# A change to a kernel

A Trainium2 kernel in raw Bass. Each change is traced through the code before it is run; then its result is given, and at the end why.

## The inputs

From the reference program:

~~~python
kernel_name = 'mk_hybrid_d1_jaxref_r4_0a09bd'
~~~

The reference program's inputs, by name, type and shape:

~~~text
L0_attn_a_sequence: float32 [1, 4096, 256]
L0_attn_a_A: float32 [256, 16]
L0_attn_a_W_B: float32 [16, 256]
L0_attn_a_b_B: float32 [16]
L0_attn_a_W_C: float32 [16, 256]
L0_attn_a_b_C: float32 [16]
L0_attn_a_W_Delta: float32 [1, 256]
L0_attn_a_b_Delta: float32 [1]
L0_attn_a_bias_Delta: float32 [1]
L0_attn_b_Wq: float32 [256, 256]
L0_attn_b_bq: float32 [256]
L0_attn_b_Wk: float32 [256, 256]
L0_attn_b_bk: float32 [256]
L0_attn_b_Wv: float32 [256, 256]
L0_attn_b_bv: float32 [256]
L0_attn_b_Wo: float32 [256, 256]
L0_attn_b_bo: float32 [256]
L0_ffn_theta: float32 [256, 256]
L0_ffn_phi: float32 [256, 256]
L0_ffn_theta_noise: float32 [256, 256]
L0_ffn_phi_noise: float32 [256, 256]
~~~

## The kernel

This version passes the check below. Parts that the changes do not touch are left out, as marked.

~~~python
from contextlib import ExitStack
import numpy as np
import concourse.bass as bass
from concourse import mybir
F32 = mybir.dt.float32
BF16 = mybir.dt.bfloat16
ACT = mybir.ActivationFunctionType
ALU = mybir.AluOpType
AXX = mybir.AxisListType.X
P = 128
S = 4096
D = 256
DH = D // P
NT = S // P
TPC = 4
CH = TPC * P
NC = S // CH
NS = 16
CPT = P // NS
NJ = D // CPT
NJH = NJ // DH
SC = 1024
NSC = S // SC
TPS = SC // P
H = 16
# ... lines 26 to 48 stand in the diff
ROUND = 1.5 * 2 ** 23
PI_IN = 3.1415925
class Chain:
    def __init__(self, eng, done, base=0):
        self.eng, self.done, self.base, self.n = eng, done, base, 0
    def link(self, ins):
        ins.then_inc(self.done, 1)
        self.n += 1
        self.eng.wait_ge(self.done, self.base + self.n)
class Mem:
    pass
def make_sems(nc, ctx, stage, names):
    return [ctx.enter_context(nc.semaphore(f"{stage}_{n}")) for n in names.split()]
def later(n):
    return not isinstance(n, int) or n > 0
def ends_apart(eng, n, body):
    body(0, True, False)
    with eng.Fori(1, n - 1) as i:
        body(i, False, False)
    body(n - 1, False, True)
def wait_apart(eng, sem, value, passed):
    eng.wait_ge(sem, value)
    eng.sem_inc(passed, 1)
def layer_stats(nc, mem, tile):
    return nc.vector.bn_stats(mem.six[:, tile, :], mem.x[:, tile, :])
def aggregate_stats(nc, mem, done):
    for t in range(NT):
        last = nc.vector.bn_aggr(mem.mv[:, t, :], mem.six[:, t, :])
    last.then_inc(done, 1)
def norm_and_project(nc, mem, io):
    with ExitStack() as ctx:
        def sb(name, shape, dt):
            return ctx.enter_context(nc.sbuf_tensor(name, shape, dt))
        NQ = NC // 2
        QTK = S // NQ
# ... lines 84 to 99 left out
        tp = ctx.enter_context(nc.psum_tensor("np_tp", [P, DH, CH], F32))
        pb = ctx.enter_context(nc.psum_tensor("np_proj", [P, 2, 3, CH], F32))
        (loaded, x_here, consts, pool_step, dve_step, stats_step, stats_done, std_ready, rstd_ready, xn_ready, t_ready,
         xnt_ready, hi_ready, rest_ready, mid_ready, lo_ready, proj_ready, proj_read, neg_ready, exp_ready, ln_ready,
         bias_ready, soft_added, passed, angles_loaded, angle_step) = make_sems(
            nc, ctx, "np", "loaded xhere consts poolstep dvestep statsstep stats std rstd xn t xnt hi rest mid lo proj "
            "projread neg exp ln bias softadded passed anglesloaded anglestep")
        x_loaded = make_sems(nc, ctx, "np", "x0 x1 x2 x3")
        with nc.Block() as block:
            @block.sync
            def _(sp):
# ... lines 111 to 117 left out
                for n, (w, e) in enumerate(((io.theta, io.theta_noise), (io.phi, io.phi_noise))):
# ... lines 119 to 124 left out
            def _(pool):
                steps = Chain(pool, pool_step)
                steps.link(nc.gpsimd.memset(mem.eps[:], EPS))
                steps.link(nc.gpsimd.memset(mem.ident[:], 0.0))
                steps.link(nc.gpsimd.affine_select(
                    out=mem.ident[:], in_=mem.ident[:], compare_op=ALU.not_equal, fill=1.0, base=0,
                    pattern=[[-1, P]], channel_multiplier=1))
                pool.sem_inc(consts, 1)
                steps.link(nc.gpsimd.memset(mask[:], 1.0))
                steps.link(nc.gpsimd.affine_select(out=mask[:], in_=mask[:], compare_op=ALU.is_ge, fill=0.0, base=0,
                                                   pattern=[[-NS, CPT]], channel_multiplier=1))
                steps.link(nc.gpsimd.affine_select(out=mask[:], in_=mask[:], compare_op=ALU.is_ge, fill=0.0,
                                                   base=NS - 1, pattern=[[NS, CPT]], channel_multiplier=-1))
                steps.link(nc.gpsimd.memset(mem.gather[:], 0.0))
                pool.sem_inc(consts, 1)
                def what_hi_leaves(i, b):
                    pool.wait_ge(hi_ready, i + 1)
                    if later(i - 1):
                        pool.wait_ge(lo_ready, i - 1)
                    nc.gpsimd.tensor_tensor(rest[:, b], xnt[:, b], mem.xp[:, 0, :, bass.ts(i, CH)],
                                            ALU.subtract).then_inc(rest_ready, 1)
                def quarter(p, first, last_quarter):
                    for b in range(2):
                        what_hi_leaves(2 * p + b, b)
                    if first:
                        steps.link(nc.gpsimd.tensor_copy(mem.ident_b[:], mem.ident[:]))
                        steps.link(nc.gpsimd.memset(mem.spread[:], 0.0))
                        v = mem.spread[:].rearrange("p j (a n) -> p j a n", n=NS)
                        steps.link(nc.gpsimd.affine_select(
                            out=v, in_=v, compare_op=ALU.not_equal, fill=1.0, base=0,
                            pattern=[[-CPT, NJH], [-1, CPT], [0, NS]], channel_multiplier=1))
                        steps.link(nc.gpsimd.memset(mem.carry[:], 0.0))
                ends_apart(pool, NQ, quarter)
            @block.vector
            def _(dve):
                def quarter_stats(q):
                    dve.wait_ge(x_here, q + 1)
                    if later(q):
# ... lines 163 to 166 left out
                    wait_apart(dve, stats_step, q + 1, passed)
                    if later(q):
                        wait_apart(dve, xn_ready, 2 * q, passed)
# ... lines 170 to 172 left out
                def reciprocals(q):
                    dve.wait_ge(std_ready, q + 1)
                    nc.vector.reciprocal(rstd[:], std[:]).then_inc(rstd_ready, 1)
                    wait_apart(dve, rstd_ready, q + 1, passed)
                def normalise(i, b):
                    if later(i - 1):
# ... lines 179 to 184 left out
                def low(i, b):
                    dve.wait_ge(mid_ready, i + 1)
                    nc.vector.tensor_tensor(mem.xp[:, 2, :, bass.ts(i, CH)], rest[:, b],
                                            mem.xp[:, 1, :, bass.ts(i, CH)], ALU.subtract).then_inc(lo_ready, 1)
                def minus_abs(q):
                    dve.wait_ge(proj_read, 2 * q + 2)
                    if later(q):
                        dve.wait_ge(soft_added, q)
                    z = mem.delta[:, bass.ts(q, QTK)]
                    nc.vector.scalar_tensor_tensor(soft[:], z, -1.0, z, ALU.mult, ALU.min).then_inc(neg_ready, 1)
                def softplus(q):
                    dve.wait_ge(ln_ready, q + 1)
                    z = mem.delta[:, bass.ts(q, QTK)]
                    nc.vector.scalar_tensor_tensor(z, z, 0.0, soft[:], ALU.max, ALU.add).then_inc(soft_added, 1)
                steps = Chain(dve, angle_step)
                def angles():
                    dve.wait_ge(angles_loaded, 64)
                    steps.link(nc.vector.tensor_tensor(ang, ang, noise[:], ALU.add))
                    steps.link(nc.vector.tensor_scalar(turns[:], ang, 1 / TWO_PI, None, ALU.mult))
                    steps.link(nc.vector.tensor_scalar(turns[:, :, 0, :], turns[:, :, 0, :], 0.25, None, ALU.add))
                    steps.link(nc.vector.tensor_scalar(turns[:], turns[:], ROUND, None, ALU.add))
                    steps.link(nc.vector.tensor_scalar(turns[:], turns[:], -ROUND, None, ALU.add))
                def in_range():
                    for c in (C1, C2, C3):
                        steps.link(nc.vector.scalar_tensor_tensor(ang, turns[:], -c, ang, ALU.mult, ALU.add))
                    steps.link(nc.vector.tensor_scalar(ang[:, :, 0, :], ang[:, :, 0, :], np.pi / 2, None, ALU.add))
                    steps.link(nc.vector.tensor_scalar(ang, ang, PI_IN, -PI_IN, ALU.min, ALU.max))
                def quarter(p, first, last_quarter):
                    if not last_quarter:
                        quarter_stats(p + 1)
                    if not first:
                        low(2 * p - 1, 1)
# ... lines 217 to 223 left out
                    low(2 * p, 0)
# ... lines 225 to 236 left out
                gather_steps.link(nc.vector.reciprocal(recip_a[:], mem.a_scale[:]))
                g = mem.gather[:].rearrange("p (g r) c -> p g r c", r=4)
                ra = recip_a[:].rearrange("p (g r) -> p g r", r=4)
                for r in range(4):
                    gather_steps.link(nc.vector.tensor_tensor(
# ... lines 242 to 245 left out
                low(NC - 1, 1)
# ... lines 247 to 249 left out
            def _(act):
# ... lines 251 to 253 left out
                def copy_turned(i, b):
                    act.wait_ge(t_ready, i + 1)
                    if later(i - 1):
                        act.wait_ge(proj_ready, i - 1)
                        act.wait_ge(rest_ready, i - 1)
                    nc.scalar.activation(xnt[:, b], tp[:], ACT.Copy).then_inc(xnt_ready, 1)
                def high(i, b):
                    act.wait_ge(xnt_ready, i + 1)
                    nc.scalar.activation(mem.xp[:, 0, :, bass.ts(i, CH)], xnt[:, b], ACT.Copy).then_inc(hi_ready, 1)
                def middle(i, b):
                    act.wait_ge(rest_ready, i + 1)
                    nc.scalar.activation(mem.xp[:, 1, :, bass.ts(i, CH)], rest[:, b], ACT.Copy).then_inc(mid_ready, 1)
                def outputs(i, b):
                    act.wait_ge(proj_ready, i + 1)
                    for n, dst in enumerate((mem.b_rep, mem.c_rep, mem.delta)):
                        last = nc.scalar.activation(dst[:, bass.ts(i, CH)], pb[:, b, n, :], ACT.Identity,
                                                    bias=bias[:, n:n + 1])
                    last.then_inc(proj_read, 1)
                def log_exp(q):
                    act.wait_ge(neg_ready, q + 1)
# ... lines 274 to 295 left out
                middle(NC - 1, 1)
                outputs(NC - 1, 1)
                log_exp(NQ - 1)
            @block.tensor
            def _(pe):
# ... lines 301 to 307 left out
                def quarter(p, first, last_quarter):
                    for b in range(2):
# ... lines 310 to 313 left out
                        if later(i - 1):
# ... lines 315 to 324 left out
def selective_scan(nc, mem):
    with ExitStack() as ctx:
        def sb(name, shape, dt):
            return ctx.enter_context(nc.sbuf_tensor(name, shape, dt))
# ... lines 329 to 331 left out
        st = sb("scan_state", [P, 2, SC], F32)
        hc = sb("scan_hc", [P, 2, SC], F32)
        ysb = sb("scan_y", [P, SC], F32)
        xr = ctx.enter_context(nc.psum_tensor("x_spread", [P, 2, SC], F32))
        yb = ctx.enter_context(nc.psum_tensor("y_sum", [P, SC], F32))
        ty = ctx.enter_context(nc.psum_tensor("y_tokens", [P, TPS, P], F32))
# ... lines 338 to 340 left out
        with nc.Block() as block:
# ... lines 342 to 383 left out
            def _(act):
                act.sem_inc(scan_done, 2)
                act.sem_inc(y_turned, 1)
                def copy_y(k):
                    act.wait_ge(y_done, k * NJH + 2)
                    act.wait_ge(y_turned, k)
                    nc.scalar.activation(ysb[:], yb[:], ACT.Copy).then_inc(y_copied, 1)
# ... lines 391 to 435 left out
            def _(pool):
# ... lines 437 to 439 left out
                def chunk(c, first, last_chunk):
                    for j in range(NJ):
                        n, b = c * NJ + j, j % 2
                        wait_apart(pool, scan_done, n + 3, pool_passed)
                        nc.gpsimd.tensor_copy(mem.carry[:, j:j + 1], st[:, b, SC - 1:SC]).then_inc(carry_saved, 1)
# ... lines 445 to 448 left out
def ffn(nc, mem, stage, out=None):
    with ExitStack() as ctx:
        def sb(name, shape):
            return ctx.enter_context(nc.sbuf_tensor(f"{stage}_{name}", shape, F32))
# ... lines 453 to 467 left out
        with nc.Block() as block:
            @block.scalar
            def _(act):
# ... lines 471 to 473 left out
                def copy_turned(u, b):
# ... lines 475 to 477 left out
                    nc.scalar.activation(xnt[:, b], tp[:, b], ACT.Copy).then_inc(xnt_ready, 1)
# ... lines 479 to 483 left out
                def pair(i, first, last_pair):
                    for b in range(2):
# ... lines 486 to 493 left out
                        if later(u - 1):
# ... lines 495 to 502 left out
            def _(dve):
                def unit_stats(u, b):
                    if later(u - 1):
# ... lines 506 to 510 left out
                    if later(u - 1):
# ... lines 512 to 515 left out
                def normalise(u, b):
# ... lines 517 to 519 left out
                    if later(u - 1):
# ... lines 521 to 526 left out
                def add_amp(u, b):
                    dve.wait_ge(amp_ready, u + 1)
                    xs = mem.x[:, bass.ts(u, UT), :]
# ... lines 530 to 557 left out
            def _(pe):
                def turn(u, b):
                    pe.wait_ge(xn_ready, u + 1)
                    if later(u - 1):
# ... lines 562 to 567 left out
                def pair(i, first, last_pair):
                    for b in range(2):
                        u = 2 * i + b
                        pe.wait_ge(xnt_ready, u + 1)
                        if later(u - 1):
# ... lines 573 to 582 left out
            if out is not None:
                @block.sync
                def _(sp):
                    ov = out.rearrange("a (t p) d -> (a p) t d", p=P)
                    with sp.Fori(0, NC) as i:
                        sp.wait_ge(x_ready, 2 * i + 2)
                        sp.dma_start(ov[:, bass.ts(i, TPC), :], mem.x[:, bass.ts(i, TPC), :]).then_inc(stored, 16)
                    sp.wait_ge(stored, 16 * NC)
def attention_project(nc, mem, io):
    with ExitStack() as ctx:
        def sb(name, shape, dt):
            return ctx.enter_context(nc.sbuf_tensor(name, shape, dt))
# ... lines 595 to 600 left out
        trig = sb("rope_trig", [P, 2, S], F32)
        xn = sb("ap_xn", [P, 2, TPC, D], F32)
        xnt = sb("ap_xnt", [P, 2, DH, CH], F32)
        std = sb("ap_std", [P, NT, 1], F32)
# ... lines 605 to 608 left out
        parts = sb("roped_parts", [P, NU, NPART, CH], BF16)
        tp = ctx.enter_context(nc.psum_tensor("ap_tp", [P, DH, CH], F32))
        vb = ctx.enter_context(nc.psum_tensor("ap_v", [P, TPC, D], F32))
        qb = ctx.enter_context(nc.psum_tensor("ap_qk", [P, NU, CH], F32))
        trig_loaded = make_sems(nc, ctx, "ap", "trig0 trig1 trig2 trig3")
        (loaded, trig_here, std_ready, rstd_ready, xn_ready, t_ready, xnt_ready, v_ready, v_read, qk_ready,
# ... lines 615 to 617 left out
        with nc.Block() as block:
            @block.sync
            def _(sp):
# ... lines 621 to 625 left out
                TQ = S // len(trig_loaded)
                for q, sem in enumerate(trig_loaded):
# ... lines 628 to 632 left out
                with sp.Fori(0, NC) as i:
                    for n in range(NU):
                        a, h = n // DH, n % DH
                        sp.wait_ge(lo_ready, i * NU + n + 1)
                        for s in range(2):
                            sp.dma_start(
                                mem.qk_parts[a, :, s, h * HP:(h + 1) * HP, bass.ts(i, CH)].rearrange("s p t -> p s t"),
                                parts[s * HP:(s + 1) * HP, n]).then_inc(stored[n], 16)
                for s in stored:
                    sp.wait_ge(s, 32 * NC)
            @block.scalar
            def _(act):
                act.wait_ge(stats_done, 1)
                nc.scalar.activation(std[:], mem.mv[:, :, 1:2], ACT.Sqrt, bias=mem.eps[:, 0:1]).then_inc(std_ready, 1)
                def copy_turned(i, b):
                    act.wait_ge(t_ready, i + 1)
                    if later(i - 1):
                        act.wait_ge(qk_ready, (i - 1) * NU)
                    nc.scalar.activation(xnt[:, b], tp[:], ACT.Copy).then_inc(xnt_ready, 1)
                def high(g, n):
                    act.wait_ge(roped_ready, g + 1)
                    if later(g - NU + 1):
                        act.wait_ge(stored[n], (g - n) * (32 // NU))
                    nc.scalar.activation(parts[:, n, 0], roped[:, n], ACT.Copy).then_inc(hi_ready, 1)
                def middle(g, n):
                    act.wait_ge(rest_ready, g + 1)
                    nc.scalar.activation(parts[:, n, 1], rest[:, n], ACT.Copy).then_inc(mid_ready, 1)
                def pair(p, first, last_pair):
                    for b in range(2):
                        i = 2 * p + b
                        for n in range(NU):
# ... lines 664 to 667 left out
                            if later(g - NU + 1):
                                act.wait_ge(terms, g - NU + 1)
                            nc.scalar.activation(swapped[0:HP, n], qb[HP:P, n], ACT.Copy)
                            nc.scalar.activation(swapped[HP:P, n], qb[0:HP, n], ACT.Copy).then_inc(swap_ready, 1)
                            if later(g):
                                high(g - 1, (n - 1) % NU)
                            if later(g - 1):
                                middle(g - 2, (n - 2) % NU)
                copy_turned(0, 0)
                ends_apart(act, NC // 2, pair)
                high(NC * NU - 1, NU - 1)
                middle(NC * NU - 2, NU - 2)
                middle(NC * NU - 1, NU - 1)
            @block.gpsimd
            def _(pool):
                def what_hi_leaves(g, n):
                    pool.wait_ge(hi_ready, g + 1)
                    if later(g - NU + 1):
# ... lines 686 to 688 left out
                def chunk(i, first, last_chunk):
                    for n in range(NU):
                        g = i * NU + n
                        pool.wait_ge(terms, g + 1)
                        if later(g - NU + 1):
# ... lines 694 to 696 left out
                        if later(g):
                            what_hi_leaves(g - 1, (n - 1) % NU)
                ends_apart(pool, NC, chunk)
                what_hi_leaves(NC * NU - 1, NU - 1)
            @block.vector
            def _(dve):
                def normalise(i, b):
                    if later(i - 1):
# ... lines 705 to 710 left out
                def low(g, n):
                    dve.wait_ge(mid_ready, g + 1)
                    nc.vector.tensor_tensor(parts[:, n, 2], rest[:, n], parts[:, n, 1], ALU.subtract).then_inc(lo_ready, 1)
                def pair(p, first, last_pair):
                    for b in range(2):
# ... lines 716 to 720 left out
                        dve.wait_ge(v_ready, i + 1)
# ... lines 722 to 724 left out
                        for n in range(NU):
                            a, h, g = n // DH, n % DH, i * NU + n
                            dve.wait_ge(swap_ready, g + 1)
                            if later(g - NU + 1):
                                dve.wait_ge(roped_ready, g - NU + 1)
                            nc.vector.scalar_tensor_tensor(term[:, n, 0], qb[:, n], b_qk[:, 0, a, h:h + 1],
                                                           trig[:, 0, bass.ts(i, CH)], ALU.add, ALU.mult)
                            nc.vector.scalar_tensor_tensor(term[:, n, 1], swapped[:, n], b_qk[:, 1, a, h:h + 1],
                                                           trig[:, 1, bass.ts(i, CH)], ALU.add,
                                                           ALU.mult).then_inc(terms, 1)
                            if later(g - 1):
                                low(g - 2, (n - 2) % NU)
# ... lines 737 to 743 left out
                ends_apart(dve, NC // 2, pair)
                low(NC * NU - 2, NU - 2)
                low(NC * NU - 1, NU - 1)
            @block.tensor
            def _(pe):
# ... lines 749 to 755 left out
                def pair(p, first, last_pair):
                    for b in range(2):
                        i = 2 * p + b
                        pe.wait_ge(xnt_ready, i + 1)
                        if later(i):
                            pe.wait_ge(v_read, i)
                        for k in range(TPC):
                            for h in range(DH):
                                last = nc.tensor.matmul(vb[:, k, :], xnt[:, b, h, k * P:(k + 1) * P], w_v[:, h, :],
                                                        start=(h == 0), stop=(h == DH - 1))
                        last.then_inc(v_ready, 1)
                        for n in range(NU):
                            a, half, g = n // DH, n % DH, i * NU + n
                            if later(g - NU + 1):
                                pe.wait_ge(terms, g - NU + 1)
                            for h in range(DH):
                                last = nc.tensor.matmul(qb[:, n, :], w_qk[:, a, h, half * P:(half + 1) * P],
                                                        xnt[:, b, h, :], start=(h == 0), stop=(h == DH - 1))
                            last.then_inc(qk_ready, 1)
                            if n == 0 and not (last_pair and b == 1):
                                turn(i + 1, 1 - b)
                turn(0, 0)
                pe.wait_ge(loaded, 80)
                ends_apart(pe, NC // 2, pair)
def attention(nc, mem):
    with ExitStack() as ctx:
        def sb(name, shape, dt):
# ... lines 783 to 792 stand in the diff
        neg_rest = sb("neg_rest", [P, QT], F32)
        neg_parts = sb("neg_parts", [P, NPART, NT], BF16)
# ... lines 795 to 826 stand in the diff
                body(2 * pair + 1, 1, False, False)
                body(2 * pair + 2, 0, False, False)
            body(H - 1, 1, False, True)
        with nc.Block() as block:
# ... lines 831 to 838 stand in the diff
                        sp.dma_start(mem.att_t[bass.ds(h * DK, DK), half * QH + j * CH:half * QH + (j + 1) * CH],
                                     acc_sb[32 * j:32 * j + DK, half, :]).then_inc(stored[half], 16)
                    sp.dma_start(mem.sums[bass.ds(h * NC + half * 4, 4), :],
                                 acc_sb[DK:DK + 97:32, half, :]).then_inc(stored[half], 16)
                def move_max(h, half, par):
                    sp.wait_ge(max_copied, 2 * h + half + 1)
                    for n in range(NPART):
                        sp.dma_start(q_rows[KR + n:KR + n + 1, par, half * QH:(half + 1) * QH]
                                     .rearrange("o (t q) -> o t q", q=P),
                                     max_rows[n * NT + half * QT:n * NT + (half + 1) * QT, :]).then_inc(max_moved, 16)
                def head(h, par, first, last):
                    if not last:
                        if first:
                            sp.wait_ge(max_ready, 2)
                        else:
                            sp.wait_ge(s_ready, h * (4 * STEPS))
                        load(h + 1, 1 - par)
                    if not first:
                        store(h - 1, 1)
                    move_max(h, 1, par)
# ... lines 859 to 865 stand in the diff
                for s in stored:
                    sp.wait_ge(s, 16 * 5 * H)
            @block.gpsimd
            def _(pool):
                nc.gpsimd.memset(v_ones[:], 1.0).then_inc(ones_set, 1)
                pool.wait_ge(ones_set, 1)
                nc.gpsimd.memset(k_rows[KR:P, :, :], 1.0).then_inc(ones_set, 1)
                pool.wait_ge(ones_set, 2)
                nc.gpsimd.memset(neg_parts[:], 0.0).then_inc(ones_set, 1)
                pool.wait_ge(ones_set, 3)
                def copy_v(h, par):
                    nc.gpsimd.tensor_copy(v_ones[:, par, :, 0:DK], mem.v[:, :, bass.ds(h * DK, DK)]).then_inc(v_ready, 1)
                copy_v(0, 0)
                copy_v(1, 1)
                with pool.Fori(0, (H - 2) // 2) as pair:
                    for par in range(2):
                        pool.wait_ge(pv_done, (2 * pair + par + 1) * STEPS)
# ... lines 883 to 909 stand in the diff
                    if last_head and half == 1:
                        return
# ... lines 912 to 934 stand in the diff
                        pe.wait_ge(v_ready, h + 1)
                    if kt == 0 and later(2 * h + half):
                        pe.wait_ge(acc_read, 2 * h + half)
                    pe.wait_ge(exp_done, h * (4 * STEPS) + 4 * t + 4)
                    for i in range(4):
                        last = nc.tensor.matmul(acc[32 * i:32 * i + VW, :], v_ones[:, par, kt, :],
                                                prob[:, t % PBUF, i * CH:(i + 1) * CH], start=(kt == 0),
                                                stop=(kt == NKT - 1), tile_position=(0, 32 * i))
                    last.then_inc(pv_done, 1)
# ... lines 944 to 970 stand in the diff
            def _(act):
                def copy_block(h, half):
                    act.wait_ge(pv_done, h * STEPS + (half + 1) * NKT)
                    if later(h):
                        act.wait_ge(stored[half], h * (16 * 5))
                    nc.scalar.activation(acc_sb[:, half, :], acc[:], ACT.Copy).then_inc(acc_read, 1)
                def head(h, par, first, last_head):
                    for t in range(STEPS):
                        if not (first and t < PBUF):
                            act.wait_ge(pv_done, h * STEPS + t - PBUF + 1)
                        for j in range(4):
                            n = 4 * t + j
                            act.wait_ge(s_ready, h * (4 * STEPS) + n + 1)
                            nc.scalar.activation(prob[:, t % PBUF, j * CH:(j + 1) * CH], sc[:, n % SB, :], ACT.Exp,
                                                 scale=SCALE).then_inc(exp_done, 1)
                        if t == 0 and not first:
# ... lines 987 to 1026 stand in the diff
                    nc.vector.tensor_tensor(neg_parts[:, 2, cols], neg_rest[:], neg_parts[:, 1, cols],
                                            ALU.subtract).then_inc(neg_ready, 1)
                def copy_turned(h, half, last=False):
# ... lines 1030 to 1057 stand in the diff
        def sb(name, shape, dt):
            return ctx.enter_context(nc.sbuf_tensor(name, shape, dt))
        w_o = sb("w_o", [P, DH, D], F32)
        b_o = sb("b_o", [P, 1, D], F32)
        att = sb("att_all", [P, DH, S], F32)
        att_n = sb("att_norm", [P, 2, DH, CH], F32)
        sums = sb("sums_all", [P, CH], F32)
        recip = sb("sums_recip", [P, CH], F32)
        to_rows = sb("to_rows", [P, DH, NC, P], F32)
        bc = ctx.enter_context(nc.psum_tensor("recip_rows", [P, 2, DH, CH], F32))
        ob = ctx.enter_context(nc.psum_tensor("ao_out", [P, 2, TPC, D], F32))
        (loaded, sums_loaded, one_hot, bias_added, recip_ready, rows_ready, att_ready, o_ready, x_ready,
         dve_passed) = make_sems(
            nc, ctx, "ao", "loaded sumsloaded onehot bias recip rows att o x passed")
        att_loaded = make_sems(nc, ctx, "ao", " ".join(f"att{i}" for i in range(NC)))
        with nc.Block() as block:
            @block.sync
            def _(sp):
                sp.dma_start(sums[:], mem.sums).then_inc(sums_loaded, 16)
                for i in range(NC):
                    sp.dma_start(att[:, :, i * CH:(i + 1) * CH],
                                 mem.att_t[:, i * CH:(i + 1) * CH].rearrange("(h p) t -> p h t", p=P)).then_inc(att_loaded[i], 16)
# ... lines 1080 to 1083 left out
            def _(pool):
                nc.gpsimd.memset(to_rows[:], 0.0).then_inc(one_hot, 1)
                pool.wait_ge(one_hot, 1)
                v = to_rows[:].rearrange("p h c (a r) -> p h c a r", r=DK)
                nc.gpsimd.affine_select(out=v, in_=v, compare_op=ALU.not_equal, fill=1.0, base=0,
                                        pattern=[[-NC * H // DH, DH], [-1, NC], [-NC, H // DH], [0, DK]],
                                        channel_multiplier=1).then_inc(one_hot, 1)
                pool.wait_ge(loaded, 32)
                with pool.Fori(0, NC) as i:
                    xs = mem.x[:, bass.ts(i, TPC), :]
                    nc.gpsimd.tensor_tensor(xs, xs, b_o[:].to_broadcast([P, TPC, D]), ALU.add).then_inc(bias_added, 1)
            @block.tensor
            def _(pe):
                def rows(i):
# ... lines 1098 to 1104 left out
                rows(0)
                pe.wait_ge(loaded, 32)
                for i in range(NC):
                    if i < NC - 1:
                        rows(i + 1)
# ... lines 1110 to 1118 left out
            def _(dve):
# ... lines 1120 to 1129 left out
                for i in range(NC):
                    if i < NC - 1:
# ... lines 1132 to 1136 left out
def hybrid_kernel(nc, io, out):
    with ExitStack() as ctx:
        def sb(name, shape, dt, where=ctx):
            return where.enter_context(nc.sbuf_tensor(name, shape, dt))
        mem = Mem()
        mem.x = sb("x_res", [P, NT, D], F32)
        mem.six = sb("bn_six", [P, NT, 6], F32)
        mem.mv = sb("mean_var", [P, NT, 2], F32)
        mem.rstd = sb("rstd", [P, NT, 1], F32)
        mem.ident = sb("ident", [P, P], F32)
        mem.ident_b = sb("ident_b", [P, P], BF16)
        mem.eps = sb("eps", [P, 1], F32)
        mem.w_ffn = sb("w_ffn", [P, DH, 2 * D], F32)
        with ExitStack() as scan:
            mem.xp = sb("x_parts", [P, NPART, DH, S], BF16, scan)
            mem.b_rep = sb("b_rep", [P, S], F32, scan)
            mem.c_rep = sb("c_rep", [P, S], F32, scan)
            mem.delta = sb("delta", [P, S], F32, scan)
# ... lines 1155 to 1161 left out
        mem.qk_parts = nc.dram_tensor("qk_parts", [2, NPART, 2, D // 2, S], BF16, kind="Internal").ap()
        attn = ExitStack()
        mem.v = sb("v_all", [P, NKT, D], F32, attn)
        attention_project(nc, mem, io)
        mem.att_t = nc.dram_tensor("att_t", [D, S], F32, kind="Internal").ap()
        mem.sums = nc.dram_tensor("att_sums", [H * NC, CH], F32, kind="Internal").ap()
# ... lines 1168 to 1171 left out
def rope_tables():
    freq = (1.0 / np.float32(10000.0) ** (np.arange(0, DK, 2, dtype=np.float32) / np.float32(DK))).astype(np.float32)
    ang = (np.arange(S, dtype=np.float32)[None, :] * freq[:, None]).astype(np.float32)
    cos, sin = np.tile(np.cos(ang), (P // DK, 1)), np.tile(np.sin(ang), (P // DK, 1))
    return np.stack([np.concatenate([cos, cos]), np.concatenate([-sin, sin])]).astype(np.float32)
def kernel(**inputs):
    import concourse.bacc as bacc
    from concourse.bass_utils import run_bass_kernel_spmd
    a = {n.removeprefix("L0_"): np.asarray(v) for n, v in inputs.items()}
    halves = lambda w: w.reshape(*w.shape[:-1], DH, P // DK, 2, DK // 2).swapaxes(-3, -2)
    by_halves = lambda w: halves(w).reshape(w.shape)
    swap = lambda w: halves(w)[..., ::-1, :, :].reshape(w.shape)
    by_state = lambda w: np.tile(w.T, (1, CPT))
    arrays = {
        "x": a["attn_a_sequence"],
        "a_tiles": a["attn_a_A"].reshape(NJ, P).T,
        "w_bcd": np.stack([by_state(a["attn_a_W_B"]), by_state(a["attn_a_W_C"]),
                           np.tile(a["attn_a_W_Delta"].T, (1, P))], axis=1),
        "bias_bcd": np.stack([np.tile(a["attn_a_b_B"], CPT), np.tile(a["attn_a_b_C"], CPT),
                              np.tile(a["attn_a_b_Delta"], P), np.tile(a["attn_a_bias_Delta"], P)], axis=1),
        "theta": a["ffn_theta"], "theta_noise": a["ffn_theta_noise"],
        "phi": a["ffn_phi"], "phi_noise": a["ffn_phi_noise"],
        "w_qk": np.stack([by_halves(w) for w in (a["attn_b_Wq"], a["attn_b_Wk"])]),
        "b_qk": np.stack([np.stack([order(b) for b in (a["attn_b_bq"], a["attn_b_bk"])]) for order in (by_halves, swap)])
        .reshape(2, 2, DH, P).transpose(3, 0, 1, 2),
        "w_v": a["attn_b_Wv"], "b_v": np.tile(a["attn_b_bv"], (P, 1)),
        "w_o": a["attn_b_Wo"], "b_o": np.tile(a["attn_b_bo"], (P, 1)),
# ... lines 1199 to 1202 left out
    arrays = {f"in_{name}": np.ascontiguousarray(value) for name, value in arrays.items()}
    for name, value in arrays.items():
        io.__dict__[name.removeprefix("in_")] = nc.dram_tensor(name, value.shape, F32, kind="ExternalInput").ap()
    out = nc.dram_tensor("out", (1, S, D), F32, kind="ExternalOutput").ap()
# ... lines 1207 to 1209 left out
~~~

## The check

Each version is built for the chip and then run in the instruction-level simulator with its race detector on. The run must end, and the outputs must be finite and agree with the reference within bounds. A version can fail by a data race, a semaphore race, a deadlock, NaN or inf, wrong values, a read of memory that it has not written, or a refusal by the build. The simulator fills memory that was never written with NaN and refuses most reads of bytes that still belong to an earlier tile.

## Change 1, to the kernel above

~~~diff
--- before.py
+++ after.py
@@ -26,23 +26,25 @@
 DK = D // H
 EPS = 1e-5
 NPART = 3
-Q_SLOTS = (0, 0, 0, 1, 1, 2)
-K_SLOTS = (0, 1, 2, 0, 1, 0)
+Q_SLOTS = (0, 0, 1, 1, 0, 2)
+K_SLOTS = (0, 1, 0, 1, 2, 0)
+Q_TWIN, K_TWIN = Q_SLOTS[:4], K_SLOTS[:4]
+LANE = DK * len(Q_TWIN)
 KR = DK * len(Q_SLOTS)
 KM = KR + NPART
 SCALE = 0.25
 QH = S // 2
 NKT = S // P
 STEPS = 2 * NKT
-SB = 3
+SB = 4
+MB = 3
 VW = 32
 PBUF = 4
 QT = QH // P
 MAXU = QT * NC
-MAXP = MAXU // 2
 LEAD = 20
-TURN_AT = 3
-SLOTS = MAXP + 1
+TURN_AT = 6
+SLOTS = MAXU + 1
 TWO_PI = 2 * np.pi
 C1, C2 = 6.28125, float(np.float32(TWO_PI - 6.28125))
 C3 = TWO_PI - C1 - C2
@@ -783,10 +785,10 @@
             return ctx.enter_context(nc.sbuf_tensor(name, shape, dt))
         q_rows = sb("q_rows", [P, 2, S], BF16)
         k_rows = sb("k_rows", [P, 2, S], BF16)
+        q_twin = sb("q_twin", [P, 2, S], BF16)
+        k_twin = sb("k_twin", [P, 2, NC // 2, CH], BF16)
         v_ones = sb("v_ones", [P, 2, NKT, VW], F32)
         prob = sb("prob", [P, PBUF, QH], F32)
-        tile_max = prob[:].rearrange("p b (t q) -> p (b t) q", q=CH)
-        max_copy = sb("max_copy", [P, 2, CH], F32)
         acc_sb = sb("acc_sb", [P, 2, CH], F32)
         part_max = sb("part_max", [P, QT, NC], F32)
         neg_max = sb("neg_max", [P, QT], F32)
@@ -795,32 +797,40 @@
         max_rows = sb("max_rows", [NPART * NT, P], BF16)
         sc = ctx.enter_context(nc.psum_tensor("scores", [P, SB, CH], F32))
         acc = ctx.enter_context(nc.psum_tensor("acc", [P, CH], F32))
-        mx = ctx.enter_context(nc.psum_tensor("max_scores", [P, 2, 2, CH], F32))
-        (rows_loaded, ones_set, v_ready, max_ready, max_read, neg_ready, max_copied, max_moved, passed, first_ready, copy_ready,
+        mx = ctx.enter_context(nc.psum_tensor("max_scores", [P, MB, CH], F32))
+        (rows_loaded, ones_set, v_ready, max_ready, max_read, neg_ready, max_copied, max_moved, passed,
          s_ready, exp_done, pv_done, acc_read, split_step, stored0, stored1) = make_sems(
-            nc, ctx, "at", "rows ones v maxready maxread neg maxcopied maxmoved passed firstready copyready s exp pv accread "
+            nc, ctx, "at", "rows ones v maxready maxread neg maxcopied maxmoved passed s exp pv accread "
             "split stored0 stored1")
         stored = (stored0, stored1)
-        LOAD = 16 * 2 * 2 * len(Q_SLOTS)
-        def pair_slot(h, half, m):
+        LOAD = 16 * 2 * 2 * (len(Q_SLOTS) + len(Q_TWIN))
+        def unit_slot(h, half, u):
             if isinstance(h, int) and (h, half) == (0, 0):
-                return m + 1
-            return (2 * h + half) * SLOTS + m + (1 if m >= TURN_AT else 0)
-        def pair_bank(h, half, m):
+                return u + 1
+            return (2 * h + half) * SLOTS + u + (1 if u >= TURN_AT else 0)
+        def unit_bank(h, half, u):
             if isinstance(h, int) and (h, half) == (0, 0):
-                return (m + 1) % 2
-            return (half * SLOTS + m + (1 if m >= TURN_AT else 0)) % 2
+                return (u + 1) % MB
+            return (u + (1 if u >= TURN_AT else 0)) % MB
         def turn_slot(h, half, last):
             return (2 * h + half + 1) * SLOTS + (0 if last else TURN_AT)
-        def turned(half, last):
-            bank = ((half + 1) * SLOTS + (0 if last else TURN_AT)) % 2
-            return mx[:, bank, 0, :].bitcast(BF16)[0:NPART * NT, 0:P]
-        def load_rows(eng, rows, which, slots, h, par):
+        def turned(last):
+            bank = 0 if last else TURN_AT % MB
+            return mx[:, bank, :].bitcast(BF16)[0:NPART * NT, 0:P]
+        def load_rows(eng, rows, base, which, slots, h, par):
             for n, part in enumerate(slots):
                 for s in range(2):
-                    eng.dma_start(rows[n * DK + s * DK // 2:n * DK + (s + 1) * DK // 2, par, :],
+                    r = base + n * DK + s * DK // 2
+                    eng.dma_start(rows[r:r + DK // 2, par, :],
                                   mem.qk_parts[which, part, s, bass.ds(h * (DK // 2), DK // 2), :]
                                   ).then_inc(rows_loaded, 16)
+        def load_even_blocks(eng, h, par):
+            for n, part in enumerate(K_TWIN):
+                for s in range(2):
+                    r = LANE + n * DK + s * DK // 2
+                    blocks = mem.qk_parts[1, part, s, bass.ds(h * (DK // 2), DK // 2), :].rearrange(
+                        "r (b o t) -> r b o t", o=2, t=CH)
+                    eng.dma_start(k_twin[r:r + DK // 2, par, :, :], blocks[:, :, 0, :]).then_inc(rows_loaded, 16)
         def heads(eng, body):
             body(0, 0, True, False)
             with eng.Fori(0, (H - 2) // 2) as pair:
@@ -831,8 +841,10 @@
             @block.sync
             def _(sp):
                 def load(h, par):
-                    load_rows(sp, q_rows, 0, Q_SLOTS, h, par)
-                    load_rows(sp, k_rows, 1, K_SLOTS, h, par)
+                    load_rows(sp, q_rows, 0, 0, Q_SLOTS, h, par)
+                    load_rows(sp, k_rows, 0, 1, K_SLOTS, h, par)
+                    load_rows(sp, q_twin, LANE, 0, Q_TWIN, h, par)
+                    load_even_blocks(sp, h, par)
                 def store(h, half):
                     wait_apart(sp, acc_read, 2 * h + half + 1, passed)
                     for j in range(4):
@@ -859,7 +871,8 @@
                     store(h, 0)
                     if not last:
                         move_max(h + 1, 0, 1 - par)
-                load_rows(sp, q_rows, 0, Q_SLOTS, 0, 0)
+                load_rows(sp, q_rows, 0, 0, Q_SLOTS, 0, 0)
+                load_rows(sp, q_twin, LANE, 0, Q_TWIN, 0, 0)
                 move_max(0, 0, 0)
                 heads(sp, head)
                 store(H - 1, 1)
@@ -883,27 +896,26 @@
                         copy_v(2 * pair + 2 + par, par)
             @block.tensor
             def _(pe):
-                def max_unit(h, half, par, n, copied=False):
-                    t, c = n // NC, n % NC
-                    if n == 0 and half == 0:
+                def max_unit(h, half, par, u):
+                    t, c = u // NC, u % NC
+                    if u == 0 and half == 0:
                         pe.wait_ge(rows_loaded, (h + 1) * LOAD)
-                    slot, m = pair_slot(h, half, n // 2), n // 2
-                    if copied and n % 2 == 0:
-                        if m >= 2:
-                            pe.wait_ge(copy_ready, m - 1)
-                    elif (copied or n % 2 == 0) and later(slot - 1):
-                        pe.wait_ge(max_read, slot - 1)
+                    slot = unit_slot(h, half, u)
+                    if later(slot - MB + 1):
+                        pe.wait_ge(max_read, slot - MB + 1)
                     q0 = (half * QT + t) * P
-                    mm = nc.tensor.matmul(mx[:, pair_bank(h, half, n // 2), n % 2, :], q_rows[0:KR, par, q0:q0 + P],
-                                          k_rows[0:KR, par, c * CH:(c + 1) * CH], start=True, stop=True)
-                    if n % 2:
-                        mm.then_inc(max_ready, 1)
-                    elif copied:
-                        mm.then_inc(first_ready, 1)
+                    out = mx[:, unit_bank(h, half, u), :]
+                    if c % 2 == 0:
+                        mm = nc.tensor.matmul(out, q_twin[LANE:P, par, q0:q0 + P], k_twin[LANE:P, par, c // 2, :],
+                                              start=True, stop=True)
+                    else:
+                        mm = nc.tensor.matmul(out, q_rows[0:LANE, par, q0:q0 + P],
+                                              k_rows[0:LANE, par, c * CH:(c + 1) * CH], start=True, stop=True)
+                    mm.then_inc(max_ready, 1)
                 def turn_max(h, half, last=False):
-                    pe.wait_ge(max_read, turn_slot(h, half, last) - 1)
+                    pe.wait_ge(max_read, turn_slot(h, half, last) - MB + 1)
                     pe.wait_ge(neg_ready, 2 * h + half + 1)
-                    nc.tensor.transpose(turned(half, last), neg_parts[:].rearrange("p s t -> p (s t)"),
+                    nc.tensor.transpose(turned(last), neg_parts[:].rearrange("p s t -> p (s t)"),
                                         mem.ident_b[:]).then_inc(max_ready, 1)
                 def max_stream(h, half, par, u, last_head):
                     nh, nhalf, npar = (h, 1, par) if half == 0 else (h + 1, 0, 1 - par)
@@ -912,23 +924,25 @@
                     if u < MAXU:
                         max_unit(nh, nhalf, npar, u)
                     elif last_head:
-                        if u == MAXU + 2 * TURN_AT:
+                        if u == MAXU + TURN_AT:
                             turn_max(h, 1, last=True)
                     else:
-                        if u == MAXU + 2 * TURN_AT:
+                        if u == MAXU + TURN_AT:
                             turn_max(nh, nhalf)
                         max_unit(h + 1, half, 1 - par, u - MAXU)
-                def scores(h, par, t, j):
+                def half_score(h, par, t, j, low, opens):
                     half, kt, n = t // NKT, t % NKT, 4 * t + j
-                    if kt == 0 and j == 0:
+                    if not low and kt == 0 and j == 0:
                         pe.wait_ge(max_moved, (2 * h + half + 1) * 16 * NPART)
-                    ago = 1 if n == 0 else SB
-                    done = h * (4 * STEPS) + n + 1 - ago
-                    if later(done):
+                    done = h * (4 * STEPS) + n + 1 - SB
+                    if opens and later(done):
                         pe.wait_ge(exp_done, done)
+                    rows = slice(0, LANE) if low else slice(LANE, KM)
                     q0 = half * QH + j * CH
-                    nc.tensor.matmul(sc[:, n % SB, :], k_rows[0:KM, par, kt * P:(kt + 1) * P],
-                                     q_rows[0:KM, par, q0:q0 + CH], start=True, stop=True).then_inc(s_ready, 1)
+                    mm = nc.tensor.matmul(sc[:, n % SB, :], k_rows[rows, par, kt * P:(kt + 1) * P],
+                                          q_rows[rows, par, q0:q0 + CH], start=opens, stop=not opens)
+                    if not opens:
+                        mm.then_inc(s_ready, 1)
                 def weigh(h, par, t):
                     half, kt = t // NKT, t % NKT
                     if t == 0:
@@ -944,27 +958,39 @@
                 def head(h, par, first, last_head):
                     for t in range(STEPS):
                         half, kt = t // NKT, t % NKT
-                        for j in range(4):
-                            if t < STEPS - 1:
-                                scores(h, par, t + 1, j)
-                            elif not last_head:
-                                scores(h + 1, 1 - par, 0, j)
-                            max_stream(h, half, par, LEAD + 4 * kt + j, last_head)
-                            if j == 1:
-                                if t > 0:
-                                    weigh(h, par, t - 1)
-                                elif not first:
-                                    weigh(h - 1, 1 - par, STEPS - 1)
+                        u = LEAD + 4 * kt
+                        sh, spar, st = (h, par, t + 1) if t < STEPS - 1 else (h + 1, 1 - par, 0)
+                        scored = t < STEPS - 1 or not last_head
+                        if scored:
+                            half_score(sh, spar, st, 0, True, True)
+                        max_stream(h, half, par, u, last_head)
+                        max_stream(h, half, par, u + 1, last_head)
+                        if scored:
+                            half_score(sh, spar, st, 0, False, False)
+                            half_score(sh, spar, st, 1, True, True)
+                            half_score(sh, spar, st, 2, False, True)
+                            half_score(sh, spar, st, 1, False, False)
+                            half_score(sh, spar, st, 2, True, False)
+                            half_score(sh, spar, st, 3, True, True)
+                        max_stream(h, half, par, u + 2, last_head)
+                        max_stream(h, half, par, u + 3, last_head)
+                        if scored:
+                            half_score(sh, spar, st, 3, False, False)
+                        if t > 0:
+                            weigh(h, par, t - 1)
+                        elif not first:
+                            weigh(h - 1, 1 - par, STEPS - 1)
                 pe.sem_inc(max_ready, 1)
                 pe.wait_ge(ones_set, 3)
-                for n in range(MAXU):
-                    max_unit(0, 0, 0, n, copied=True)
-                for n in range(LEAD):
-                    if n == 2 * TURN_AT:
+                for u in range(MAXU):
+                    max_unit(0, 0, 0, u)
+                for u in range(LEAD):
+                    if u == TURN_AT:
                         turn_max(0, 0)
-                    max_unit(0, 1, 0, n)
+                    max_unit(0, 1, 0, u)
                 for j in range(4):
-                    scores(0, 0, 0, j)
+                    half_score(0, 0, 0, j, True, True)
+                    half_score(0, 0, 0, j, False, False)
                 heads(pe, head)
                 weigh(H - 1, 1, STEPS - 1)
             @block.scalar
@@ -987,40 +1013,23 @@
                             copy_block(h - 1, 1)
                         if t == NKT:
                             copy_block(h, 0)
-                load_rows(act, k_rows, 1, K_SLOTS, 0, 0)
-                for m in range(MAXP):
-                    act.wait_ge(first_ready, m + 1)
-                    if m >= 2:
-                        act.wait_ge(max_read, pair_slot(0, 0, m - 2) + 1)
-                    nc.scalar.activation(max_copy[:, m % 2, :], mx[:, pair_bank(0, 0, m), 0, :],
-                                         ACT.Copy).then_inc(copy_ready, 1)
+                load_rows(act, k_rows, 0, 1, K_SLOTS, 0, 0)
+                load_even_blocks(act, 0, 0)
                 heads(act, head)
                 copy_block(H - 1, 1)
             @block.vector
             def _(dve):
-                def max_pairs(h, half, first, end):
-                    for m in range(first, end):
-                        t, c = 2 * m // NC, 2 * m % NC
-                        dve.wait_ge(max_ready, pair_slot(h, half, m) + 1)
-                        nc.vector.tensor_reduce(part_max[:, t, c:c + 2], mx[:, pair_bank(h, half, m), :, :], AXX,
+                def max_units(h, half, first, end):
+                    for u in range(first, end):
+                        t, c = u // NC, u % NC
+                        dve.wait_ge(max_ready, unit_slot(h, half, u) + 1)
+                        nc.vector.tensor_reduce(part_max[:, t, c:c + 1], mx[:, unit_bank(h, half, u), :], AXX,
                                                 ALU.max).then_inc(max_read, 1)
-                def first_pairs():
-                    for m in range(MAXP):
-                        t, n = m // (NC // 2), m % (NC // 2)
-                        dve.wait_ge(copy_ready, m + 1)
-                        dve.wait_ge(max_ready, pair_slot(0, 0, m) + 1)
-                        if m:
-                            dve.wait_ge(max_read, pair_slot(0, 0, m - 1) + 1)
-                        out = tile_max[:, t, :] if n == NC // 2 - 1 else acc_sb[:, n % 2, :]
-                        start = acc_sb[:, (n - 1) % 2, CH - 1:CH] if n else float(-np.finfo(np.float32).max)
-                        nc.vector.tensor_tensor_scan(out, mx[:, pair_bank(0, 0, m), 1, :], max_copy[:, m % 2, :], start,
-                                                     ALU.max, ALU.max).then_inc(max_read, 1)
-                def split_max(h, half, scanned=False):
+                def split_max(h, half):
                     b, cols = 2 * h + half, slice(half * QT, (half + 1) * QT)
-                    dve.wait_ge(max_read, pair_slot(h, half, MAXP - 1) + 1)
+                    dve.wait_ge(max_read, unit_slot(h, half, MAXU - 1) + 1)
                     steps = Chain(dve, split_step, b * 4)
-                    source = tile_max[:, :, CH - 1:CH] if scanned else part_max[:]
-                    steps.link(nc.vector.tensor_reduce(neg_max[:], source, AXX, ALU.max, negate=True))
+                    steps.link(nc.vector.tensor_reduce(neg_max[:], part_max[:], AXX, ALU.max, negate=True))
                     steps.link(nc.vector.tensor_copy(neg_parts[:, 0, cols], neg_max[:]))
                     steps.link(nc.vector.tensor_tensor(neg_rest[:], neg_max[:], neg_parts[:, 0, cols], ALU.subtract))
                     steps.link(nc.vector.tensor_copy(neg_parts[:, 1, cols], neg_rest[:]))
@@ -1030,28 +1039,28 @@
                     if later(2 * h + half):
                         dve.wait_ge(max_moved, (2 * h + half) * (16 * NPART))
                     dve.wait_ge(max_ready, turn_slot(h, half, last) + 1)
-                    copy = nc.vector.tensor_copy(max_rows[:], turned(half, last))
+                    copy = nc.vector.tensor_copy(max_rows[:], turned(last))
                     copy.then_inc(max_copied, 1)
                     dve.wait_ge(max_copied, 2 * h + half + 1)
                     dve.sem_inc(max_read, 1)
                 def head(h, par, first, last_head):
                     for half in range(1 if last_head else 2):
                         nh, nhalf = (h, 1) if half == 0 else (h + 1, 0)
-                        max_pairs(nh, nhalf, LEAD // 2, MAXP)
+                        max_units(nh, nhalf, LEAD, MAXU)
                         split_max(nh, nhalf)
                         if last_head:
                             copy_turned(nh, nhalf, last=True)
                         else:
-                            max_pairs(h + 1, half, 0, TURN_AT)
+                            max_units(h + 1, half, 0, TURN_AT)
                             copy_turned(nh, nhalf)
-                            max_pairs(h + 1, half, TURN_AT, LEAD // 2)
+                            max_units(h + 1, half, TURN_AT, LEAD)
                 dve.sem_inc(max_read, 1)
                 dve.wait_ge(ones_set, 3)
-                first_pairs()
-                split_max(0, 0, scanned=True)
-                max_pairs(0, 1, 0, TURN_AT)
+                max_units(0, 0, 0, MAXU)
+                split_max(0, 0)
+                max_units(0, 1, 0, TURN_AT)
                 copy_turned(0, 0)
-                max_pairs(0, 1, TURN_AT, LEAD // 2)
+                max_units(0, 1, TURN_AT, LEAD)
                 heads(dve, head)
 def attention_output(nc, mem, io):
     with ExitStack() as ctx:
~~~

### Trace

1. The hunks in order:
   - Constants: slots are reordered, `LANE` = 64, `SB` = 4, `MB` = 3, `TURN_AT` = 6 and `SLOTS` = 129. `MAXP` goes.
   - Allocations: `q_twin` and `k_twin` are added. `max_copy` and the view `tile_max` go.
   - PSUM and semaphores: `mx` becomes [P, 3, CH]. Two semaphores go, `LOAD` changes, and the slot and bank functions and the row loaders are rewritten.
   - Sync queue: `load` and the first loads gain twin copies.
   - PE: `max_unit` uses partitions 0-63 or 64-127, and each score becomes two accumulating matmuls. `head` interleaves them and puts `weigh` last.
   - Scalar: the copies for the first pass go, and the even-block loads come in.
   - Vector: the scan goes, and one reduce per unit replaces reduces over pairs.

2. Space. PSUM: `sc` 4 banks + `acc` 1 + `mx` 3 = 8, exactly all of it. SBUF per partition grows by 16 KiB (`q_twin`) + 8 KiB (`k_twin`) − 4 KiB (`max_copy`). The large tensors are q_rows 16, k_rows 16, q_twin 16, k_twin 8, v_ones 8, prob 32, acc_sb 4, x 32, v 32 and w_ffn 4, about 168 KiB plus small ones. That is far below 208.

3. Names. The semaphore tuple has 9 + 7 = 16 targets, and the string has 16 words. Every use of `MAXP`, `pair_slot`, `tile_max`, `copy_ready` and `first_ready` is in a replaced line.

4. Products. The six (q, k) pairs are now 00, 01, 10, 11, 02, 20, the same set as before. The first four fill rows 0-63; 02, 20 and the three max rows fill 64-98, and `KM` = 99. The maxima use four products only. Does that alter the result? The maximum is a common shift for numerator and `sums`, so a small error cancels in the division.

5. Twin data. `k_twin` row = 64 + 16n + 8s, last range 120-127. The rearrangement gives b = 4, o = 2, t = 512, and `blocks[:, :, 0, :]` holds blocks 0, 2, 4, 6. `c // 2` for c = 6 is 3, which is block 6. `q_twin` is filled over the same partitions. Each partition read is written.

6. Load count. Head 0: the sync queue issues 12 + 8 DMAs, the scalar queue 12 + 8; 40 × 16 = 640. `LOAD` = 16·4·10 = 640. PE waits `(h + 1) * LOAD` at u = 0, half 0. Head 1's loads start only at `max_ready` 2, which needs the initial `sem_inc` and the first max matmul, after PE passed the 640 wait. Only the full counts are awaited.

7. Overwriting loads. `load(h + 1, 1 - par)` waits `s_ready` = 256h. By then all closing matmuls of head h−1 are complete, and its max units came earlier in the same PE queue. The Trainium skill's TensorE page states that MATMULs start and end in program order, so both twins are free too.

8. Slots and banks of `mx`. (0,0): slots 1..128, banks (u+1)%3. (0,1): u = 0..5 are slots 129..134, banks 0,1,2,0,1,2; the turn is slot 135, bank 0; u = 6 is slot 136, bank 1. As 129 = 3·43, every later half repeats this. The last unit of (15,1) is 31·129 + 128 = 4127, and the last turn is 4128, bank 0. `turned` names bank 0 in both cases.

9. Reuse of a bank. Slot s waits `max_read` ≥ s − 2. Slot k's reader brings the count to k + 1, given the initial increment, so slot s−3 has been read. Slot 3 waits 1, and bank 0 was unused. Slot 135 waits 133, so slot 132 is read. Slot 138 (bank 0) waits 136, met by the `sem_inc` that follows `wait_ge(max_copied, ...)`, hence after the copy of the turned tile. No overlap is found.

10. Does the vector engine stall against PE around the split? `split_max(0, 0)` waits `max_read` 129, which its own reads supply. PE meanwhile fills slots 129-130 and 131; slot 131 needs 129. Turn 135 waits `neg_ready` 1, from the split. The vector engine then reads six units and takes the turn. Head order: u = 134 occurs at kt = 28, j = 2; the next half's scores start at kt = 31, so the turn precedes the move they await. Last head: turn at u = 134 in half 0, matched by `copy_turned(..., last=True)`.

11. `part_max`. Unit u writes [u//8, u%8]; all 128 entries are written for each half before `split_max`. The next half's writes come after the linked reduce of it. No stale or unwritten value remains.

12. Scores. Closing order in a step is high 0, high 1, low 2, high 3, so `s_ready` rises in the order n, n+1, n+2, n+3, as the exponentials expect. The bank is n%4, and an opening matmul waits `exp_done` n − 3 relative to the head: n = 4 waits 1, the exponential of n = 0, same bank. In head 0, n = 3 needs no wait. Last: n = 255 waits 252. Each open group has its own bank, so `start=True` clears no other group's bits.

13. Max rows. The low half reads 0-63 only, which `move_max` never writes. The first high matmul at kt = 0 is j = 0, and it waits `max_moved`; high 2 and high 1 come later in that queue. The ones in `k_rows` 96-98 were awaited by `ones_set` 3.

14. `weigh` now ends a step. Step 0 of head 1: scores n = 4..7 wait exponentials 257..260, which the scalar queue issues before `copy_block(0, 1)`. Then `weigh(0, 63)` brings `pv_done` to 64, releasing that copy. Step 32: scores of t = 33 need exponentials of 32, ahead of `copy_block(h, 0)`; then `weigh(31)` releases it, and `weigh(32)` waits `acc_read` 2h+1. `prob` slot t%4 needs weigh(t−4), issued at step t−3. No cycle.

15. Row tiles in one bank. Low and high halves write one `sc` bank from row tiles 0 and 64. The PSUM page of the Trainium skill warns that two TensorE writes from different row tiles into one bank collide if simultaneous. In the steady step, low 0 and high 0 have two max matmuls between them, low 1 and high 1 have high 2, high 2 and low 2 have high 1, low 3 and high 3 two max matmuls. An intervening matmul uses the row group of one of the two each time, so it likely keeps them apart.

16. Step 15 does not cover the prologue: `half_score(0, 0, 0, j, True, True)` is followed at once by `half_score(0, 0, 0, j, False, False)`, same bank. For j = 0 `max_moved` gives probable distance, for j = 1..3 nothing does. Late in the last head, where `max_stream` adds nothing, low 0 and high 0 are adjacent too. On silicon this is exposed to a collision. Whether the check treats two in-order PE writes of one accumulation as a conflict is not settled by the printed lines; by program order the sums are right.

17. Operand legality. Both operands of each half share the start partition 0 or 64, K is 64 or 35, N is 512, and output is fp32 in one bank. The tile position is not given, and start 64 is a valid row tile. The reduce reads one PSUM operand and writes fp32 to SBUF.

18. Weighing: counts, banks, loads and values all close. The riskiest access is the adjacent pair of row tiles in step 16. What closes it for values is the in-order completion of MATMULs, and what stays open is a bank-conflict report. A pass is the likelier forecast, with a PSUM bank conflict as the main alternative.

Verdict before the run: it passes the check (chance of passing: 66 in 100).

### Result

The version failed with a data race.

~~~text
PsumBankConflict: PSUM bank conflict (core 0): PE WRITE(scores) and the earlier PE WRITE(scores) both use PSUM bank 0, partitions 0-31, and nothing orders them: the earlier instruction is PE instruction #1670 and engine PE is only synchronized with PE instructions through #1666. PSUM collision: two Tensor Engine matmuls from different row tiles (stationary operands at SBUF partitions 0 and 64, tiling mode 64x128) write the same PSUM bank quadrant (partitions 0-127 and 0-127) without ordering. The PE array runs different row tiles of one tiling mode concurrently; on trn2 this is NRT error 1004 (PSUM_COLLISION) at 4 or more fp32 columns per matmul and silently wrong sums at 1-2 columns.
Prior Instruction I-6588 :  PE Matmult out=[dt.float32@scores_set:[[2048, 128], [1, 512]]] in=[dt.bfloat16@q_rows_set:[[8192, 64], [1, 512]], dt.bfloat16@k_rows_set:[[8192, 64], [1, 128]]] start_tensor_calc=True stop_tensor_calc=False tile_size=(64, 128) tile_position=(0, 0) 
Current Instruction I-6590 :  PE Matmult wait:S[at_maxmoved]>=48 out=[dt.float32@scores_set:[[2048, 128], [1, 512]]] in=[dt.bfloat16@q_rows_set+524288:[[8192, 35], [1, 512]], dt.bfloat16@k_rows_set+524288:[[8192, 35], [1, 128]]] start_tensor_calc=False stop_tensor_calc=True tile_size=(64, 128) tile_position=(64, 0)  update:S[at_s]++1
~~~

## Trying a fix

Step 16 found it: the message's prior I-6588 (row tile 0) and current I-6590 (row tile 64, `at_maxmoved` >= 48) are the j = 0 pair in scores bank 0. PE is synchronized through #1666, not #1670. Every close must wait on its opener, including the pairs step 15 trusted.

~~~diff
--- before.py
+++ after.py
@@ -800,7 +800,7 @@
         mx = ctx.enter_context(nc.psum_tensor("max_scores", [P, MB, CH], F32))
         (rows_loaded, ones_set, v_ready, max_ready, max_read, neg_ready, max_copied, max_moved, passed,
-         s_ready, exp_done, pv_done, acc_read, split_step, stored0, stored1) = make_sems(
+         s_ready, exp_done, pv_done, acc_read, split_step, stored0, stored1, opened) = make_sems(
             nc, ctx, "at", "rows ones v maxready maxread neg maxcopied maxmoved passed s exp pv accread "
-            "split stored0 stored1")
+            "split stored0 stored1 opened")
         stored = (stored0, stored1)
         LOAD = 16 * 2 * 2 * (len(Q_SLOTS) + len(Q_TWIN))
@@ -938,10 +938,11 @@
                     if opens and later(done):
                         pe.wait_ge(exp_done, done)
+                    if not opens:
+                        pe.wait_ge(opened, h * (4 * STEPS) + n + 1)
                     rows = slice(0, LANE) if low else slice(LANE, KM)
                     q0 = half * QH + j * CH
                     mm = nc.tensor.matmul(sc[:, n % SB, :], k_rows[rows, par, kt * P:(kt + 1) * P],
                                           q_rows[rows, par, q0:q0 + CH], start=opens, stop=not opens)
-                    if not opens:
-                        mm.then_inc(s_ready, 1)
+                    mm.then_inc(opened if opens else s_ready, 1)
                 def weigh(h, par, t):
                     half, kt = t // NKT, t % NKT
~~~

Openers are issued in the order n, n+1, n+2, n+3, so the count 256h + n + 1 includes the opener of score n, and each opener precedes its close in the queue: no deadlock. The close of j = 1 leaves the opener of j = 2 uncounted, but that increment follows the counted ones. One semaphore is added where two went. The later heads have not been run, so a hidden second fault is the main risk. Chance of passing: 79 in 100.

The patched version passed the check.

The run confirms that a wait on `opened` before each closing matmul orders the two row tiles and that the counts end without deadlock; it was not run on a chip. This cures the fault and keeps the split scores. It gives up any overlap of a score's two halves. "Every close must wait on its opener" is proven by no run for the pairs of step 15, since no version ran without their waits after the prologue was mended.

## Why change 1 failed

The deciding rule is in the message and in the Trainium skill's PSUM page: different row tiles of one tiling mode may not write one bank × quadrant at the same time, and software must order them. In-order issue and completion still let them overlap in time.

Before the change each score was one matmul over `k_rows[0:KM, ...]` and `q_rows[0:KM, ...]`, so one matmul made the whole score, and the next write of its bank waited until the exponential had read it.

A chip is exposed too. The PSUM page reports error 1004, measured, for such writes at 4 or more fp32 columns; here there are 512. The wait on `max_moved` may separate the prologue's j = 0 pair in practice, but it does not depend on the low matmul, and the pairs of j = 1..3 have no wait between their halves.

The trace in hindsight. Step 16 found the exact pair and cited adjacency, then called it "not settled by the printed lines", and step 18 discounted it. Step 15 had already cited the warning that decides it. The assumption was that in-order completion of MATMULs orders the two writes; that does not prevent overlap in time, because the TensorE page has row tiles running concurrently, about 4 ns apart at the start. The slices `slice(0, LANE)` and `slice(LANE, KM)` with one `sc[:, n % SB, :]` showed it.

Step 16's "by program order the sums are right" and step 18's claim that in-order completion closes the access for values rest on the same assumption; neither holds for a chip, where the two writes may collide.

Step 15's claim that an intervening matmul "keeps them apart" in the steady loop names no wait on the opener, and no run tested it: the failing version stopped in the prologue, and the patched version waits on `opened` there too. That wait also covers the adjacent low 0 and high 0 late in the last head, and low 3 and high 3, which are adjacent there as well and which step 16 did not list. The other counts checked (the load count 640, slots 135 and 4128, 8 banks) hold.

To carry over. When matmuls from different row tiles of one tiling mode write one PSUM bank on the same quadrant, as the two halves of the split contraction do here, look for a semaphore wait that covers the first matmul, or an explicit drain, before the second is issued; PE queue order and in-order completion do not supply it.
